# A change to a kernel

A Trainium2 kernel in raw Bass for eight cores. Each change is traced through the code before it is run; then its result is given, and at the end why.

## The kernel

This version passes the check below. Parts that the changes do not touch are left out, as marked.

~~~python
import concourse.bass as bass
from concourse import mybir
from contextlib import ExitStack
fp32 = mybir.dt.float32
f32r = mybir.dt.float32r
bf16 = mybir.dt.bfloat16
ALU = mybir.AluOpType
ACT = mybir.ActivationFunctionType
AX = mybir.AxisListType
NCORES = 8
H = 16
def flamingo_rows(nc, x, ctxT, wq, wk, wv, wo, cols, rows, Wr, W1, W2, b2, out):
    D = b2.shape[1]
    E = b2.shape[0]
    DK = D // H
    KT = D // 128
    ST = x.shape[1] // D
    S = 128 * ST
    F = W1.shape[2] // KT
# ... lines 20 to 24 left out
    NCH = 4
# ... lines 26 to 29 left out
    TN = -(-T // TP)
# ... lines 31 to 34 left out
    HR_ = DK * SLOTS
    MAX_HI, MAX_LO = NB, SLOTS + NB
    HG = 2
    NG = H // HG
    GP = 128 // (HG * DK)
    STRIP = 32
    VC = DK + 1
    PAR = 128 // (HG * STRIP)
    STEPS = -(-TN // PAR)
    PR = 4
    BK, BQ, BV, B1 = 0, KT, 2 * KT, 3 * KT
    NCOLS = 3 * KT + E * FT
    BO, BR, GX, GF = 0, D, D + E, D + E + 1
    NROWS = D + E + 2
    def tile_rows(n):
        return min(TP, T - n * TP)
    def step_tiles(step):
        return range(PAR * step, min(PAR * step + PAR, TN))
    def chunk(c):
        return slice(CHUNK[c], CHUNK[c + 1])
# ... lines 55 to 58 left out
    with ExitStack() as es:
        def buf(stack, name, shape, dt=fp32):
            return stack.enter_context(nc.sbuf_tensor(name, shape, dt))
        sems = {}
        def S_(name):
            if name not in sems:
                sems[name] = es.enter_context(nc.semaphore(name))
            return sems[name]
        psum = es.enter_context(nc.psum_tensor("psum", [128, 8 * 512], fp32))
# ... lines 68 to 74 stand in the diff
        ident = cols_c[:, NCOLS:NCOLS + 128]
        rows_b = buf(es, "rows_b", [128, NROWS])
        tg = buf(es, "tg", [128, 2])
        x_sb = buf(es, "x_sb", [128, ST, D])
        xn = buf(es, "xn", [128, ST, D])
        xT_hi = buf(es, "xT_hi", [128, KT, S], f32r)
        xT_lo = buf(es, "xT_lo", [128, KT, S], f32r)
# ... lines 82 to 84 left out
        rstd = buf(es, "rstd", [128, ST])
        neg_half = buf(es, "neg_half", [128, ST])
        wo_hi = buf(es, "wo_hi", [128, KT, D], f32r)
        wo_lo = buf(es, "wo_lo", [128, KT, D], f32r)
        wr_raw = buf(es, "wr_raw", [128, KT, E])
        wr_hi = buf(es, "wr_hi", [128, KT, E], f32r)
# ... lines 91 to 111 stand in the diff
        cT_lo = buf(early, "cT_lo", [128, KT, TW], f32r)
        kp = [buf(early, f"kp_{n}", [128, KT, TW], f32r) for n in ("hi", "lo")]
        qp = [buf(early, f"qp_{n}", [128, KT, S], f32r) for n in ("hi", "lo")]
        w_raw = {n: buf(early, f"w{n}_raw", [128, KT, D]) for n in "kqvo"}
        w_hi = {n: buf(early, f"w{n}_hi", [128, KT, D], f32r) for n in "kqv"}
        w_lo = {n: buf(early, f"w{n}_lo", [128, KT, D], f32r) for n in "kqv"}
        w_hi["o"], w_lo["o"] = wo_hi, wo_lo
        early_bytes = 5 * KT * TW * 4 + 2 * KT * S * 4 + 10 * KT * D * 4
        early.close()
        w1_raw = [buf(es, f"w1_raw{i}", [128, KT, F]) for i in range(2)]
        w2_raw = [buf(es, f"w2_raw{i}", [128, FT, D]) for i in range(2)]
        w1 = [[buf(es, "w1_hi0", [128, KT, F], f32r), buf(es, "w1_lo0", [128, KT, F], f32r)]]
        w2 = [[buf(es, "w2_hi0", [128, FT, D], f32r), buf(es, "w2_lo0", [128, FT, D], f32r)]]
        left = early_bytes - 8 * KT * F * 4
        buf(es, "rest_of_projections", [128, left // 4 + 256])
        NKEEP = 1
        HR = 4
# ... lines 129 to 134 stand in the diff
        w2.append([buf(es, "w2_hi1", [128, FT, D], f32r), buf(es, "w2_lo1", [128, FT, D], f32r)])
        y_keep = [buf(es, f"y_keep{e}", [128, ST, D]) for e in range(NKEEP)]
        r_sb = [buf(es, f"r_sb{i}", [128, S]) for i in range(HR)]
        h_hi = [buf(es, f"h_hi{i}", [128, S], f32r) for i in range(HR)]
        h_lo = [buf(es, f"h_lo{i}", [128, S], f32r) for i in range(HR)]
        JOBS = [("x",), ("k", 0, 0), ("k", 1, 0), ("q",), ("k", 0, 1), ("v", 0), ("v", 1), ("k", 0, 2), ("k", 0, 3),
# ... lines 141 to 143 left out
        job_at = {job: i for i, job in enumerate(JOBS)}
        LOWS = [job for job in JOBS if job[0] != "v"]
        low_at = {job: i for i, job in enumerate(LOWS)}
        def wait_low(eng, job):
            eng.wait_ge(S_("low_made"), low_at[job] + 1)
        def stack_k(eng, g, first, end, done):
            m, hp = divmod(g, GP)
            eng.wait_ge(S_("rows_set"), g + 2)
            for j in range(NB):
                eng.dma_start(k_st[j:128:SLOTS, g, CHUNK[first]:CHUNK[end]].bitcast(fp32),
                              kp[KPARTS[j]][hp:128:GP, m, CHUNK[first]:CHUNK[end]].bitcast(fp32))\
                   .then_inc(S_(done), 16)
        def stack_q(eng, m):
            eng.wait_ge(S_("rows_set"), 1)
            for j in range(NB):
                eng.dma_start(q_st[j:128:SLOTS, GP * m:GP * m + GP, :].bitcast(fp32),
# ... lines 160 to 165 left out
        def ring_bank(job):
            return bank[4 + job_at[job] % RING]
        UNITS = ST * NCH
        LEAD, TURN_AFTER = 4, 2
        def units(g, first, end):
            order = [(st, c) for c in range(NCH) for st in range(ST)]
            return [("unit", g, *u, i) for i, u in enumerate(order)][first:end] if g < NG else []
# ... lines 173 to 205 stand in the diff
            eng.wait_ge(S_(f"c_hi{c}"), 1)
            eng.tensor_tensor(cT_lo[:, :, chunk(c)], raw_chunk(c), cT_hi[:, :, chunk(c)].bitcast(fp32),
                              ALU.subtract).then_inc(S_(f"c_lo{c}"), 1)
        SPLIT_STEPS = 2
        def split_maxima(eng):
            return [
                lambda: eng.tensor_copy(mpad[:, :, :, MAX_HI], mx[:, :, :]),
                lambda: eng.tensor_tensor(mpad[:, :, :, MAX_LO], mx[:, :, :], mpad[:, :, :, MAX_HI].bitcast(fp32),
                                          ALU.subtract)]
        LAG_V = 1
# ... lines 216 to 226 stand in the diff
        GATES_AT = 18
        ADD_AT = {max(GATES_AT + 5 + e, 0 if e < NKEEP else (e + 1) * FT + LAG + 1): e for e in range(E - 1)}
        def expert_out(e, i):
            return bank[(3, 1)[i]][:, 0:D] if e == E - 1 else bank[2 + e % 2][:, D * i:D * i + D]
        def hi_piece(e, q):
            dst = (w1 if q < PIECES // 2 else w2)[e % 2][0]
            src = (w1_raw if q < PIECES // 2 else w2_raw)[e % 2]
            n = KT * F // (PIECES // 2)
            o = q % (PIECES // 2) * n
            return [t.rearrange("p a b -> p (a b)")[:, o:o + n] for t in (dst, src)]
        def lo_part(e, q):
            dst, raw = hi_piece(e, q)
            n = KT * F // (PIECES // 2)
            o = q % (PIECES // 2) * n
            lo = (w1 if q < PIECES // 2 else w2)[e % 2][1].rearrange("p a b -> p (a b)")[:, o:o + n]
            return lo, raw, dst
        def wait_lo(eng, e, second):
            if e == 0:
                eng.wait_ge(S_("we_lo_first"), LO_PIECES if second else LO_PIECES // 2)
            else:
                eng.wait_ge(S_("we_lo"), (e - 1) * PIECES + (PIECES if second else PIECES // 2))
# ... lines 248 to 253 left out
        with nc.Block() as block:
            @block.sync
            def _(eng):
# ... lines 257 to 276 left out
                eng.dma_start(cols_c[:, :], cols).then_inc(S_("cols_in"), 16)
# ... lines 278 to 281 left out
                eng.dma_start(rows_b[:, :], rows.broadcast_to([128, NROWS])).then_inc(S_("late_in"), 16)
# ... lines 283 to 308 left out
                for g in range(GP, NG):
# ... lines 310 to 314 left out
                for g in range(NG):
                    for c in range(0, NCH, NCH // 2):
                        wait_k(eng, g, c)
                for e in range(E):
                    load_expert(e)
                for i in range(ST):
                    eng.wait_ge(S_("x_added"), ST * E + i + 1)
# ... lines 322 to 324 left out
            def _(eng):
# ... lines 326 to 328 left out
                eng.memset(carry[:, :, :, 1:E].rearrange("p a i e -> p (a i) e"), 1.0).then_inc(S_("gate_consts"), 1)
                eng.memset(carry[:, :, :, 0:1].rearrange("p a i e -> p (a i e)"), 0.0).then_inc(S_("gate_consts"), 1)
                for k in range(E):
# ... lines 332 to 334 left out
                eng.memset(v_sb[:, :, :, DK:VC].rearrange("p n h c -> p (n h c)"), 1.0).then_inc(S_("v_init"), 1)
# ... lines 336 to 343 left out
                def weight_lo(n):
                    eng.wait_ge(S_(f"w{n}_hi"), 1)
                    eng.tensor_tensor(w_lo[n][:, :, :], w_raw[n][:, :, :], w_hi[n][:, :, :].bitcast(fp32),
                                      ALU.subtract).then_inc(S_(f"w{n}_split"), 1)
                inverse_deviation(0)
                weight_lo("v")
                ctx_lo(eng, 3)
# ... lines 351 to 357 stand in the diff
                weight_lo("o")
                def expert_lo(e, q):
                    dst, raw, hi = lo_piece(e, q)
                    eng.wait_ge(S_("we_hi"), e * PIECES + (q + 1) * PIECES // LO_PIECES)
                    eng.tensor_tensor(dst, raw, hi.bitcast(fp32), ALU.subtract).then_inc(S_("we_lo_first"), 1)
                for g in range(1, NG):
                    eng.wait_ge(S_("mx_made"), g + 1)
                    for i, step in enumerate(split_maxima(eng)):
# ... lines 366 to 370 left out
                eng.wait_ge(S_("gate_consts"), 3 + E)
# ... lines 372 to 374 left out
            def _(eng):
                def weight_hi(n):
                    eng.wait_ge(S_(f"w{n}_in"), 16)
                    eng.activation(w_hi[n][:, :, :], w_raw[n][:, :, :], ACT.Copy).then_inc(S_(f"w{n}_hi"), 1)
                def ctx_hi(c):
                    eng.wait_ge(S_(f"ctx_in{c}"), 16)
                    eng.activation(cT_hi[:, :, chunk(c)], raw_chunk(c), ACT.Copy).then_inc(S_(f"c_hi{c}"), 1)
                def evacuate(job):
# ... lines 383 to 385 left out
                    if job[0] == "x":
                        eng.activation(xT_hi[:, :, :].rearrange("p k s -> p (k s)"), src, ACT.Copy)\
                           .then_inc(S_("proj_read"), 1)
                    elif job[0] == "v":
# ... lines 390 to 392 left out
                        eng.activation(
                            v_sb[0:r, tiles[0]:tiles[-1] + 1, :, 0:DK].rearrange("p n h c -> p (n h) c"),
                            src[0:r, 0:D * len(tiles)].rearrange("p (n c) -> p n c", c=DK), ACT.Copy)\
                           .then_inc(S_("proj_read"), 1)
                    else:
# ... lines 398 to 400 left out
                        else:
                            places = [(S * m, S, qp[0][:, m, :], BQ + m) for m in range(KT)]
                        for o, w, dst, b in places:
                            last = eng.activation(dst, src[:, o:o + w], ACT.Identity, bias=cols_c[:, b:b + 1])
# ... lines 405 to 425 left out
                eng.activation(wr_hi[:, :, :], wr_raw[:, :, :], ACT.Copy).then_inc(S_("wr_hi"), 1)
                for n in range(2, 7):
                    evacuate(("v", n))
                def expert_hi(e, q):
                    dst, raw = hi_piece(e, q)
                    eng.wait_ge(S_(f"w{1 if q < PIECES // 2 else 2}_in{e % 2}"), (e // 2 + 1) * 16)
                    if e >= 2:
                        eng.wait_ge(S_("h_made" if q < PIECES // 2 else "y_made"), (e - 1) * FT)
# ... lines 434 to 446 stand in the diff
                        gs = g * STEPS + step
                        eng.wait_ge(S_("scores_made"), gs + 1)
                        tiles = step_tiles(step)
                        r = tile_rows(tiles[0])
                        for h in range(HG):
                            eng.activation(prob[gs % PR][0:r, 0:len(tiles), h, :],
# ... lines 453 to 468 stand in the diff
                def keep(e):
                    eng.wait_ge(S_("y_made"), (e + 1) * FT)
                    eng.activation(y_keep[e][:, :, :].rearrange("p i d -> p (i d)"), bank[2 + e % 2], ACT.Copy)\
                       .then_inc(S_("y_kept"), 1)
                for j in range(NH):
                    e, f = j // FT, j % FT
                    eng.wait_ge(S_("h_made"), j + 1)
                    if j % 2 == 0:
                        if j >= HR:
                            eng.wait_ge(S_("y_made"), j - HR + 1)
                        eng.activation(h_hi[j % HR][:, :], bank[4 + j % 4][:, 0:S], ACT.Relu,
                                       bias=cols_c[:, B1 + j:B1 + j + 1]).then_inc(S_("h_hi_even"), 1)
                    if j >= HR:
                        eng.wait_ge(S_("h_split"), j - HR + 1)
                    eng.activation(r_sb[j % HR][:, :], bank[4 + j % 4][:, 0:S], ACT.Relu,
                                   bias=cols_c[:, B1 + j:B1 + j + 1]).then_inc(S_("relu_made"), 1)
                    if e + 1 < E:
# ... lines 486 to 489 left out
            def _(eng):
                def row_stats(n):
# ... lines 492 to 499 left out
                    eng.tensor_scalar(vpe[:, :], mv[:, :, 1], EPS, None, ALU.add).then_inc(S_("var_made"), 1)
                def normalise(n):
                    eng.wait_ge(S_("rstd_made"), n + 1)
                    for i in range(ST):
                        eng.tensor_scalar(xn[:, i, :], x_sb[:, i, :], mv[:, i, 0:1], rstd[:, i:i + 1],
                                          ALU.subtract, ALU.mult).then_inc(S_("xn_made"), 1)
                def low_part(job):
                    src = ring_bank(job)
                    eng.wait_ge(S_("proj_read"), job_at[job] + 1)
                    if job[0] == "x":
                        last = eng.tensor_tensor(xT_lo[:, :, :].rearrange("p k s -> p (k s)"), src,
                                                 xT_hi[:, :, :].rearrange("p k s -> p (k s)").bitcast(fp32),
                                                 ALU.subtract)
                    else:
                        if job[0] == "k":
                            _, m, c = job
                            places = [(0, width(c), kp[1][:, m, chunk(c)], kp[0][:, m, chunk(c)], BK + m)]
                        else:
                            places = [(S * m, S, qp[1][:, m, :], qp[0][:, m, :], BQ + m) for m in range(KT)]
                        for o, w, dst, hi, b in places:
                            last = eng.scalar_tensor_tensor(dst, src[:, o:o + w], cols_c[:, b:b + 1],
                                                            hi.bitcast(fp32), ALU.add, ALU.subtract)
                    last.then_inc(S_("low_made"), 1)
# ... lines 523 to 533 left out
                eng.tensor_tensor(w_lo["k"][:, :, :], w_raw["k"][:, :, :], w_hi["k"][:, :, :].bitcast(fp32),
                                  ALU.subtract).then_inc(S_("wk_split"), 1)
                low_part(("x",))
                eng.wait_ge(S_("wq_hi"), 1)
                eng.tensor_tensor(w_lo["q"][:, :, :], w_raw["q"][:, :, :], w_hi["q"][:, :, :].bitcast(fp32),
                                  ALU.subtract).then_inc(S_("wq_split"), 1)
                ctx_hi(1)
                ctx_lo(eng, 1)
                low_part(("k", 0, 0))
                low_part(("k", 1, 0))
                low_part(("q",))
                ctx_lo(eng, 2)
                low_part(("k", 0, 1))
                ctx_hi(3)
                def prepare_routes():
                    eng.wait_ge(S_("tanh_made"), 1)
                    eng.wait_ge(S_("wr_hi"), 1)
                    eng.tensor_tensor(wr_lo[:, :, :], wr_raw[:, :, :], wr_hi[:, :, :].bitcast(fp32), ALU.subtract)\
                       .then_inc(S_("wr_split"), 1)
                    eng.tensor_scalar(br_half[:, :], rows_b[:, BR:BR + E], 0.5, None, ALU.mult)\
                       .then_inc(S_("br_halved"), 1)
                def maximum(g, st, c, u):
                    item = ("unit", g, st, c, u)
                    eng.wait_ge(S_("slot_made"), pos_of[item] + 1)
                    if u == 0 and g >= 2:
                        eng.wait_ge(S_("mx_made"), g - 1)
                    eng.tensor_reduce(mx2[:, g % 2, st, :, c],
                                      slot_of(item).rearrange("p (h t) -> p h t", h=HG)[:, :, 0:real_width(c)],
                                      AX.X, ALU.max).then_inc(S_("slot_read"), 1)
                    if u == UNITS - 1:
                        eng.wait_ge(S_("slot_read"), pos_of[item] + 1)
                        if g > 1:
                            eng.wait_ge(S_("late_m_step"), (g - 1) * SPLIT_STEPS)
                        eng.tensor_reduce(mx[:, :, :], mx2[:, g % 2, :, :, :], AX.X, ALU.max).then_inc(S_("mx_made"), 1)
                    if g == 0 and u == UNITS - 1:
                        eng.wait_ge(S_("mx_made"), 1)
                        eng.wait_ge(S_("mpad_zero"), 1)
                        for i, step in enumerate(split_maxima(eng)):
                            step().then_inc(S_("m_step"), 1)
                            if i + 1 < SPLIT_STEPS:
                                eng.wait_ge(S_("m_step"), i + 1)
                def maxima_in(g):
                    item = ("turn", g)
                    eng.wait_ge(S_("slot_made"), pos_of[item] + 1)
                    eng.tensor_tensor(q_st[:, g, :], slot_of(item)[:, 0:S], q_st[:, g, :].bitcast(fp32), ALU.add)\
# ... lines 579 to 624 stand in the diff
                           .then_inc(S_("residual_made"), 1)
                    READ[kind](*more)
                eng.wait_ge(S_("o_projected"), 1)
                eng.wait_ge(S_("residual_made"), 1)
                eng.scalar_tensor_tensor(x_sb[:, :, :].rearrange("p i d -> p (i d)"), bank[2], tg[:, 0:1],
                                         xn[:, :, :].rearrange("p i d -> p (i d)"), ALU.mult, ALU.add)\
# ... lines 631 to 634 left out
                for k in range(KT):
                    eng.wait_ge(S_("y_hi"), k + 1)
                    eng.tensor_tensor(xT_lo[:, k, :], bank[k][:, 0:S], xT_hi[:, k, :].bitcast(fp32), ALU.subtract)\
                       .then_inc(S_("y_lo"), 1)
                def expert_lo(e, q):
                    dst, raw, hi = lo_part(e, q)
                    eng.wait_ge(S_("we_hi"), e * PIECES + q + 1)
                    eng.tensor_tensor(dst, raw, hi.bitcast(fp32), ALU.subtract).then_inc(S_("we_lo"), 1)
                def hidden_parts(j):
# ... lines 644 to 649 left out
                    if e + 1 < E:
# ... lines 651 to 659 left out
                    eng.tensor_tensor(h_lo[j % HR][:, :], r_sb[j % HR][:, :], h_hi[j % HR][:, :].bitcast(fp32),
                                      ALU.subtract).then_inc(S_("h_split"), 1)
                def gate_steps():
                    step = S_("gate_step")
                    rank_top = ranked[:, :, 0:1].broadcast_to([128, ST, E])
                    eng.wait_ge(S_("logits_turned"), 1)
                    eng.wait_ge(S_("br_halved"), 1)
                    eng.scalar_tensor_tensor(xs[:, :, :], bank[1][:, 0:ST * E].rearrange("p (i e) -> p i e", i=ST), 0.5,
                                             br_half[:, :].rearrange("p (a e) -> p a e", a=1)
                                             .broadcast_to([128, ST, E]), ALU.mult, ALU.add).then_inc(step, 1)
# ... lines 670 to 675 left out
                    eng.tensor_tensor(powers[:, 0, :, :], ranked[:, :, :], rank_top, ALU.subtract).then_inc(step, 1)
# ... lines 677 to 682 left out
                    eng.wait_ge(S_("gate_consts"), 3 + E)
                    eng.tensor_tensor_scan(sums[:, :, :, :].rearrange("p a i e -> p (a i e)"),
                                           carry[:, :, :, :].rearrange("p a i e -> p (a i e)"),
                                           powers[:, :, :, :].rearrange("p a i e -> p (a i e)"), 0.0,
                                           ALU.mult, ALU.add).then_inc(step, 1)
                    yield
                    eng.wait_ge(step, 6)
                    eng.tensor_tensor(mean[:, :, :], sums[:, 0, :, :], size_r[:, :, :], ALU.mult).then_inc(step, 1)
                    yield
                    eng.wait_ge(step, 7)
                    eng.tensor_tensor(z2[:, :, :], mean[:, :, :], sums[:, 0, :, :], ALU.mult).then_inc(step, 1)
# ... lines 694 to 699 left out
                    eng.tensor_scalar(zz[:, :, :], zz[:, :, :], 1.0, 0.0, ALU.add, ALU.max).then_inc(step, 1)
                    yield
                    eng.wait_ge(step, 10)
                    eng.tensor_tensor(z2[:, :, :], zz[:, :, :], size_r[:, :, :], ALU.mult).then_inc(step, 1)
# ... lines 704 to 707 left out
                    eng.tensor_tensor(tau_k[:, :, :], mean[:, :, :], root[:, :, :], ALU.subtract).then_inc(step, 1)
# ... lines 709 to 716 left out
                    eng.tensor_tensor(tau[:, :, :], tau[:, :, :], ranked[:, :, 0:1], ALU.add).then_inc(step, 1)
# ... lines 718 to 727 left out
                    eng.tensor_reduce(total[:, :, :], z2[:, :, :], AX.X, ALU.add).then_inc(step, 1)
                    yield
                    eng.wait_ge(step, 18)
                    eng.reciprocal(total[:, :, :], total[:, :, :]).then_inc(step, 1)
# ... lines 732 to 741 left out
                    eng.tensor_scalar(gate[:, :, :], gate[:, :, :], tg[:, 1:2], None, ALU.mult).then_inc(step, 1)
# ... lines 743 to 747 left out
                def copy_gates():
                    eng.wait_ge(S_("gates_turned"), 1)
                    eng.tensor_copy(gT[:, :], bank[1][0:E, 0:S]).then_inc(S_("gT_made"), 1)
# ... lines 751 to 768 left out
                for j in range(NH):
                    hidden_parts(j)
                    if j == 1:
                        eng.wait_ge(S_("routed"), 1)
                        eng.tensor_copy(gT[:, :], bank[0][0:E, 0:S]).then_inc(S_("logits_copied"), 1)
# ... lines 774 to 780 left out
                for i in range(ST):
                    if i < ST - 1:
                        eng.wait_ge(S_("last_rows"), i + 1)
                    else:
                        eng.wait_ge(S_("y_made"), E * FT)
                    add_expert(E - 1, i, expert_out(E - 1, i))
            @block.tensor
            def _(eng):
                def stay_warm(n, dst, rows):
                    for _ in range(n):
                        last = eng.matmul(dst[:, 0:rows.shape[1]], rows[:, 0:128], rows, start=True, stop=True)
                    return last
# ... lines 793 to 800 left out
                def project(job):
                    at = job_at[job]
                    dst = ring_bank(job)
# ... lines 804 to 807 left out
                    if job[0] == "k":
# ... lines 809 to 811 left out
                        last = three(dst[:, 0:width(c)],
                                     lambda a, k: (w_hi, w_lo)[a]["k"][:, k, 128 * m:128 * m + 128],
                                     lambda a, k: (cT_hi, cT_lo)[a][:, k, chunk(c)])
                    elif job[0] == "x":
                        eng.wait_ge(S_("cols_in"), 16)
                        for i in range(ST):
                            eng.wait_ge(S_("xn_made"), i + 1)
                            for k in range(KT):
                                last = eng.transpose(dst[:, S * k + 128 * i:S * k + 128 * i + 128],
                                                     xn[:, i, 128 * k:128 * k + 128], ident[:, :])
                    elif job[0] == "q":
                        eng.wait_ge(S_("wq_split"), 1)
                        wait_low(eng, ("x",))
                        for m in range(KT):
                            last = three(dst[:, S * m:S * m + S],
                                         lambda a, k: (w_hi, w_lo)[a]["q"][:, k, 128 * m:128 * m + 128],
                                         lambda a, k: (xT_hi, xT_lo)[a][:, k, :], clear=(m == 0))
                    else:
# ... lines 830 to 834 left out
                        for t, n in enumerate(range(2 * job[1], min(2 * job[1] + 2, TN))):
                            r = tile_rows(n)
                            last = three(dst[0:r, D * t:D * t + D],
# ... lines 838 to 840 left out
                def wait_slot(item):
                    if slot_needs(item) > 0:
                        eng.wait_ge(S_("slot_read"), slot_needs(item))
                def max_unit(g, st, c, u):
                    item = ("unit", g, st, c, u)
                    if u == 0:
                        wait_q(eng, g // GP)
                    if u == 0 or g == 0 and st == 0:
                        wait_k(eng, g, c)
                    wait_slot(item)
                    for h in range(HG):
                        rows = slice(HR_ * h, HR_ * h + HR_)
                        last = eng.matmul(slot_of(item)[:, 512 * h:512 * h + width(c)],
                                          q_st[rows, g, 128 * st:128 * st + 128], k_st[rows, g, chunk(c)],
                                          start=True, stop=True)
# ... lines 856 to 862 stand in the diff
                        eng.wait_ge(S_("late_m_step"), g * SPLIT_STEPS)
                    wait_slot(item)
                    for i in range(ST):
                        last = eng.matmul(slot_of(item)[:, 128 * i:128 * i + 128],
# ... lines 867 to 890 stand in the diff
                    max_unit(*units(g, u, u + 1)[0][1:])
                def first_keys():
                    for a, b in ((0, 0), (0, 1), (1, 0)):
                        if a:
                            eng.wait_ge(S_("wk_split"), 1)
# ... lines 896 to 900 left out
                        for m in range(KT):
                            for k in range(KT):
                                last = eng.matmul(ring_bank(("k", m, 0))[:, 0:width(0)],
                                                  (w_hi, w_lo)[a]["k"][:, k, 128 * m:128 * m + 128],
                                                  (cT_hi, cT_lo)[b][:, k, chunk(0)], start=(k == 0 and not a and not b),
                                                  stop=(k == KT - 1 and a == 1), skip_group_check=True)
# ... lines 907 to 909 left out
                stay_warm(WARM_KEYS, bank[0], warm_bf[:, :])
# ... lines 911 to 933 left out
                project(("v", 5))
                turn_max(0)
                unit_at(1, 2)
                project(("v", 6))
                unit_at(1, 3)
# ... lines 939 to 945 stand in the diff
                            last = eng.matmul(score_bank(gs, h)[0:tile_rows(n), S * t:S * t + S],
                                              k_st[rows, g, n * TP:n * TP + tile_rows(n)], q_st[rows, g, :],
                                              start=(t == 0), stop=True, skip_group_check=True)
                    last.then_inc(S_("scores_made"), 1)
                def weigh_v(gs):
                    g, step = divmod(gs, STEPS)
                    if step == 0 and g:
                        eng.wait_ge(S_("o_copied"), g)
                    eng.wait_ge(S_("exp_made"), HG * (gs + 1))
                    for n in step_tiles(step):
                        for h in range(HG):
                            o = STRIP * (HG * (n % PAR) + h)
                            last = eng.matmul(pv_acc[o:o + VC, 0:S], v_sb[0:tile_rows(n), n, g * HG + h, :],
                                              prob[gs % PR][0:tile_rows(n), n % PAR, h, :],
# ... lines 960 to 969 stand in the diff
                                              (wo_hi, wo_lo)[c][:, k, :],
                                              start=(k == 0 and i == 0 and (a, c) == (0, 0)),
                                              stop=(k == KT - 1 and a == 1), skip_group_check=True)
                    return last
                eng.wait_ge(S_("proj_read"), NJ)
                for gs in range(NG * STEPS):
                    g, step = divmod(gs, STEPS)
                    if step == 0:
                        eng.wait_ge(S_("slot_read"), pos_of["turn", g] + 1)
                    scores(gs)
                    for item in ITEMS[g][step][0]:
                        MAKE[item[0]](*item[1:])
                    for done in PV_AFTER[gs]:
# ... lines 983 to 997 stand in the diff
                for i in range(ST):
                    eng.wait_ge(S_("xn_made"), ST + i + 1)
                    for k in range(KT):
                        last = eng.transpose(bank[k][:, 128 * i:128 * i + 128], xn[:, i, 128 * k:128 * k + 128],
                                             ident[:, :])
                        if i == ST - 1:
                            last.then_inc(S_("y_turned"), 1)
                def hidden(j):
# ... lines 1006 to 1011 left out
                    for n, (k, a, c) in enumerate(passes):
                        if j == 0:
                            eng.wait_ge(S_("y_lo" if c else "y_hi"), k + 1)
                        last = eng.matmul(bank[4 + j % 4][:, 0:S], w1[e % 2][a][:, k, 128 * f:128 * f + 128],
                                          (xT_hi, xT_lo)[c][:, k, :], start=(n == 0), stop=(n == len(passes) - 1),
                                          skip_group_check=True)
                    last.then_inc(S_("h_made"), 1)
                def expert_rows(j):
# ... lines 1020 to 1028 left out
                    for i in range(ST):
                        for a, c in ((0, 0), (0, 1), (1, 0)):
                            last = eng.matmul(expert_out(e, i),
                                              (h_hi, h_lo)[a][j % HR][:, 128 * i:128 * i + 128],
                                              w2[e % 2][c][:, f, :],
                                              start=(f == 0 and (i == 0 or e == E - 1) and (a, c) == (0, 0)),
                                              stop=(f == FT - 1 and (a, c) == (1, 0)), skip_group_check=True)
# ... lines 1036 to 1073 left out
def kernel(**inputs):
# ... lines 1075 to 1079 left out
    B, S, D = x.shape
    E, F = a["L0_ffn_b1"].shape
    DK = D // H
# ... lines 1083 to 1089 left out
        lead, (rows, n) = w.shape[:-2], w.shape[-2:]
        return np.moveaxis(w.reshape(*lead, rows // 128, 128, n), -3, -2).reshape(*lead, 128, rows // 128 * n)
    def by_chunk(c):
        n = c.shape[1]
        w = (n + n % 2) // 4 // 2 * 2
        first = n + n % 2 - 3 * w
# ... lines 1096 to 1124 left out
~~~

## The check

Each version is built for the chip and then run in the instruction-level simulator with its race detector on. The run must end, and the outputs must be finite and agree with the reference within bounds. A version can fail by a data race, a semaphore race, a deadlock, NaN or inf, wrong values, a read of memory that it has not written, or a refusal by the build. The simulator fills memory that was never written with NaN and refuses most reads of bytes that still belong to an earlier tile. The race detector takes semaphore waits and drains, with what follows from them, as order. Queue order serves between TensorE's matmuls and transposes, except in the row-tile case below; on another engine it does not order a compute instruction's write after an earlier compute instruction's read, whatever the distance. It also counts as data races, when nothing orders them, two engines on one PSUM bank and 32-partition quadrant, reads included; two matmuls from different row tiles of one tiling mode into one bank and quadrant; and two Pool instructions in which different Q7 cores both read or both write the same 16 partitions, the cores being counted from each operand's start partition. A wait on an engine's compute instruction covers its earlier compute instructions. Most reads of SBUF or PSUM bytes last written under another tensor's name are refused, padding included.

## Change 1, to the kernel above

~~~diff
--- before.py
+++ after.py
@@ -68,7 +68,8 @@
         bank = [psum[:, 512 * i:512 * i + 512] for i in range(8)]
         slot = [psum[:, 0:1024], psum[:, 1024:2048]]
         pv_acc = bank[7]
-        fold = buf(es, "fold", [128, HG * STRIP])
+        fold_v = buf(es, "fold_v", [128, HG, DK])
+        fold_sum = buf(es, "fold_sum", [128, HG, DK])
         ident_r = buf(es, "ident_r", [128, 128], f32r)
         warm_bf = buf(es, "warm_bf", [128, 128], bf16)
         cols_c = buf(es, "cols_c", [128, NCOLS + 128])
@@ -91,21 +92,20 @@
         wr_lo = buf(es, "wr_lo", [128, KT, E], f32r)
         b2_sb = buf(es, "b2_sb", [E, D])
         v_sb = buf(es, "v_sb", [128, TN, H, VC])
-        o_sb = buf(es, "o_sb", [128, S])
-        a_st = buf(es, "a_st", [128, ST, D])
         aT_hi = buf(es, "aT_hi", [128, KT, S], f32r)
         aT_lo = buf(es, "aT_lo", [128, KT, S], f32r)
         mx2 = buf(es, "mx2", [128, 2, ST, HG, NCH])
         mx = buf(es, "mx", [128, ST, HG])
         mpad = buf(es, "mpad", [128, ST, HG, HR_], f32r)
-        rec = buf(es, "rec", [128, ST, HG])
+        rec = buf(es, "rec", [128, S])
+        divided = buf(es, "divided", [128, S])
         xs, zz, z2, gate, mean, tau_k, root, size_r, half_c = [
             buf(es, n, [128, ST, E]) for n in ("xs", "zz", "z2", "gate", "mean", "tau_k", "root", "size_r", "half_c")]
         ranked = buf(es, "ranked", [128, ST, E])
         powers, sums, carry = [buf(es, n, [128, 2, ST, E]) for n in ("powers", "sums", "carry")]
         br_half = buf(es, "br_half", [128, E])
         tau, total = [buf(es, n, [128, ST, 1]) for n in ("tau", "total")]
-        gT = buf(es, "gT", [E, S])
+        gT = rec[0:E, :]
         early = ExitStack()
         ctx_raw = buf(early, "ctx_raw", [128, KT * TW])
         cT_hi = buf(early, "cT_hi", [128, KT, TW], f32r)
@@ -129,6 +129,8 @@
         att = ExitStack()
         k_st = buf(att, "k_st", [128, NG, TW], f32r)
         q_st = buf(att, "q_st", [128, NG, S], f32r)
+        NO = NG - 1
+        o_sb = buf(att, "o_sb", [128, NO, S])
         prob = [buf(att, f"prob{i}", [128, PAR, HG, S]) for i in range(PR)]
         att.close()
         w1.append([buf(es, "w1_hi1", [128, KT, F], f32r), buf(es, "w1_lo1", [128, KT, F], f32r)])
@@ -173,33 +175,45 @@
         def with_turn(g, more):
             return more + units(g + 1, 0, TURN_AFTER) + [("turn", g)] + units(g + 1, TURN_AFTER, LEAD)
         PRO = with_turn(0, units(0, 0, UNITS))
-        ITEM_PLAN = ((1, 1), (0, 1), (0, 0), (1, 0), (1, 1), (1, 0), (1, 1))
-        NORM_AT, TURNED_AT = 2, 5
+        ITEM_PLAN = ((1, 0), (1, 0), (1, 1), (0, 1), (1, 0), (1, 1), (1, 0))
+        FOLD_AT = (1, 3)
+        QUARTER = S // GP
         GK = NG // KT
         def group_items(g):
-            queue = with_turn(g + 1, units(g + 1, LEAD, UNITS)) if g + 1 < NG else []
+            queue = units(g + 1, LEAD, UNITS) + (units(g + 2, 0, TURN_AFTER) or [None] * TURN_AFTER) \
+                + [("turn", g + 1)] + units(g + 2, TURN_AFTER, LEAD) if g + 1 < NG else []
             steps = []
             for first, second in ITEM_PLAN:
-                steps.append((queue[:first], queue[first:first + second]))
-                queue = queue[first + second:]
+                here, queue = queue[:first + second], queue[first + second:]
+                steps.append(([item for item in here[:first] if item], [item for item in here[first:] if item]))
             assert not queue
-            if g:
-                steps[NORM_AT][0].insert(0, ("output", g - 1))
-                if g % GK == 0:
-                    steps[TURNED_AT][1].append(("attn", g // GK - 1))
+            if g == NG - 1:
+                for k in range(KT):
+                    steps[FOLD_AT[k]][0].append(("fold", k))
             return steps
         ITEMS = [group_items(g) for g in range(NG)]
         THROUGH = PRO + [item for steps in ITEMS for first, second in steps for item in first + second] \
-            + [("output", NG - 1), ("attn", KT - 1)]
+            + [("last", NG - 1)]
         pos_of = {item: i for i, item in enumerate(THROUGH)}
-        LAST_OUTPUT = pos_of["output", NG - 1]
+        LAST_FOLD = pos_of["last", NG - 1]
+        def folded(k):
+            return range(GK * k, min(GK * k + GK, NG - 1))
+        FIRST_FOLD = pos_of["fold", 0]
         def slot_of(item):
-            return slot[0] if pos_of[item] >= LAST_OUTPUT else slot[pos_of[item] % 2]
+            return slot[pos_of[item] % 2]
+        def slot_needs(item):
+            return pos_of[item] - 1
+        def sums_and_values(item, w):
+            own = bank[item[1]] if item[0] == "fold" else bank[0]
+            return own[:, 0:w], own[:, 256:256 + w]
+        LAST_BANKS = [4 + (HG * (NG - 1) * STEPS + i) % 3 for i in range(3)]
+        LAST_BANKS.insert(1, 3)
         def score_bank(gs, h):
+            if gs >= (NG - 1) * STEPS:
+                return bank[LAST_BANKS[(HG * (gs - (NG - 1) * STEPS) + h) % 4]]
             return bank[4 + (HG * gs + h) % 3]
-        def slot_needs(item):
-            p = pos_of[item]
-            return p if p >= LAST_OUTPUT else p - 1
+        def exps_before(gs):
+            return HG * (gs - 1) if gs > (NG - 1) * STEPS else HG * gs - 1
         def raw_chunk(c):
             return ctx_raw[:, KT * CHUNK[c]:KT * CHUNK[c + 1]].rearrange("p (k t) -> p k t", k=KT)
         def ctx_lo(eng, c):
@@ -216,11 +230,11 @@
         PV_AFTER = [[gs - LAG_V] if gs >= LAG_V else [] for gs in range(NG * STEPS)]
         PIECES = 8
         LO_PIECES = 4
-        W_FIRST = 2
+        W_FIRST, W_STEPS = 2, (2, 5)
         LO_FIRST = NG - LO_PIECES
         NH = E * FT
         LAG = 3
-        WARM_START, WARM_KEYS, WARM_TURN, WARM_NORM, WARM_SPLIT = 80, 6, 7, 32, 4
+        WARM_START, WARM_KEYS, WARM_COPY, WARM_TURN, WARM_NORM, WARM_SPLIT = 80, 6, 2, 8, 32, 4
         ROUTE_AT = 5
         GATE_STEPS = 22
         ROOT_STEP = 11
@@ -351,7 +365,12 @@
                 set_rows(1)
                 eng.wait_ge(S_("cols_in"), 16)
                 eng.tensor_copy(ident_r[:, :], ident[:, :]).then_inc(S_("ident_made"), 1)
-                eng.tensor_tensor(fold[:, :], ident[:, 0:HG * STRIP], ident[:, HG * STRIP:128], ALU.add)\
+                of_tile = [ident[:, HG * STRIP * n:HG * STRIP * (n + 1)].rearrange("p (h c) -> p h c", h=HG)
+                           for n in range(PAR)]
+                eng.tensor_tensor(fold_v[:, :, :], of_tile[0][:, :, 0:DK], of_tile[1][:, :, 0:DK], ALU.add)\
+                   .then_inc(S_("ident_made"), 1)
+                eng.tensor_tensor(fold_sum[:, :, :], of_tile[0][:, :, DK:VC].broadcast_to([128, HG, DK]),
+                                  of_tile[1][:, :, DK:VC].broadcast_to([128, HG, DK]), ALU.add)\
                    .then_inc(S_("ident_made"), 1)
                 for g in range(2, NG):
                     set_rows(g)
@@ -434,13 +453,9 @@
                     eng.activation(dst, raw, ACT.Copy).then_inc(S_("we_hi"), 1)
                 def copy_output(g):
                     eng.wait_ge(S_("pv_step"), (g + 1) * STEPS)
-                    if g:
-                        eng.wait_ge(S_("slot_made"), pos_of["output", g - 1] + 1)
-                    eng.activation(o_sb[:, :], pv_acc[:, 0:S], ACT.Copy).then_inc(S_("o_copied"), 1)
-                def attn_hi(k):
-                    eng.wait_ge(S_("slot_made"), pos_of["attn", k] + 1)
-                    eng.activation(aT_hi[:, k, :], slot_of(("attn", k))[:, 0:S], ACT.Identity,
-                                   bias=cols_c[:, BV + k:BV + k + 1]).then_inc(S_("attn_hi"), 1)
+                    if g >= NO:
+                        eng.wait_ge(S_("slot_made"), pos_of["fold", (g - NO) // GK] + 1)
+                    eng.activation(o_sb[:, g % NO, :], pv_acc[:, 0:S], ACT.Copy).then_inc(S_("o_copied"), 1)
                 piece = 0
                 for g in range(NG):
                     for step in range(STEPS):
@@ -453,16 +468,12 @@
                                            score_bank(gs, h)[0:r, 0:S * len(tiles)]
                                            .rearrange("p (n s) -> p n s", s=S), ACT.Exp, scale=float(DK) ** -0.5)\
                                .then_inc(S_("exp_made"), 1)
-                        for item in ITEMS[g][step][1]:
-                            if item[0] == "attn":
-                                attn_hi(item[1])
                         if g and step == LAG_V - 1:
                             copy_output(g - 1)
-                        if g >= W_FIRST and step % 2 == 0 and piece < PIECES:
+                        if g >= W_FIRST and step in W_STEPS and piece < PIECES:
                             expert_hi(0, piece)
                             piece += 1
                 copy_output(NG - 1)
-                attn_hi(KT - 1)
                 for k in range(KT):
                     eng.wait_ge(S_("y_turned"), k + 1)
                     eng.activation(xT_hi[:, k, :], bank[k][:, 0:S], ACT.Copy).then_inc(S_("y_hi"), 1)
@@ -579,46 +590,48 @@
                        .then_inc(S_("slot_read"), 1)
                     if g == 0:
                         prepare_routes()
-                def divide(g):
-                    item = ("output", g)
+                def parts_of_attn(k, rows):
+                    eng.tensor_scalar(aT_hi[rows, k, :], divided[rows, :], cols_c[rows, BV + k:BV + k + 1], None, ALU.add)\
+                       .then_inc(S_("attn_hi"), 1)
+                def low_of_attn(k, rows):
+                    eng.scalar_tensor_tensor(aT_lo[rows, k, :], divided[rows, :], cols_c[rows, BV + k:BV + k + 1],
+                                             aT_hi[rows, k, :].bitcast(fp32), ALU.add, ALU.subtract)\
+                       .then_inc(S_("slot_read"), 1)
+                def divide(k):
+                    item = ("fold", k)
+                    rows = slice(0, HG * DK * len(folded(k)))
+                    eng.wait_ge(S_("sums_made"), k + 1)
+                    sums, values = sums_and_values(item, S)
+                    eng.reciprocal(rec[rows, :], sums[rows, :]).then_inc(S_("rec_made"), 1)
+                    eng.wait_ge(S_("rec_made"), k + 1)
                     eng.wait_ge(S_("slot_made"), pos_of[item] + 1)
-                    turned = slot_of(item)[:, 0:ST * HG * STRIP].rearrange("p (i h c) -> p i h c", i=ST, h=HG)
-                    eng.reciprocal(rec[:, :, :], turned[:, :, :, DK]).then_inc(S_("rec_made"), 1)
-                    eng.wait_ge(S_("rec_made"), g + 1)
-                    eng.tensor_tensor(
-                        a_st[:, :, g * HG * DK:(g + 1) * HG * DK].rearrange("p i (h c) -> p i h c", h=HG),
-                        turned[:, :, :, 0:DK],
-                        rec[:, :, :].rearrange("p i (h a) -> p i h a", a=1).broadcast_to([128, ST, HG, DK]),
-                        ALU.mult).then_inc(S_("slot_read"), 1)
-                def attn_lo(k):
-                    item = ("attn", k)
+                    eng.tensor_tensor(divided[rows, :], values[rows, :], rec[rows, :], ALU.mult)\
+                       .then_inc(S_("o_divided"), 1)
+                    eng.wait_ge(S_("o_divided"), k + 1)
+                    parts_of_attn(k, rows)
                     eng.wait_ge(S_("attn_hi"), k + 1)
-                    eng.scalar_tensor_tensor(aT_lo[:, k, :], slot_of(item)[:, 0:S], cols_c[:, BV + k:BV + k + 1],
-                                             aT_hi[:, k, :].bitcast(fp32), ALU.add, ALU.subtract)\
-                       .then_inc(S_("slot_read"), 1)
-                def maximum_at(g, u):
-                    maximum(*units(g, u, u + 1)[0][1:])
-                maximum_at(0, 0)
-                maximum_at(0, 1)
-                low_part(("k", 0, 2))
-                maximum_at(0, 2)
-                low_part(("k", 0, 3))
-                maximum_at(0, 3)
-                low_part(("k", 1, 1))
-                maximum_at(0, 4)
-                maximum_at(0, 5)
-                low_part(("k", 1, 2))
-                maximum_at(0, 6)
-                low_part(("k", 1, 3))
-                maximum_at(0, 7)
-                for u in range(TURN_AFTER):
-                    maximum_at(1, u)
-                maxima_in(0)
-                for u in range(TURN_AFTER, LEAD):
-                    maximum_at(1, u)
-                READ = dict(unit=maximum, turn=maxima_in, output=divide, attn=attn_lo)
+                    low_of_attn(k, rows)
+                def divide_last(g):
+                    item = ("last", g)
+                    w = HG * DK
+                    rows = slice(w * (g % GK), w * (g % GK) + w)
+                    eng.wait_ge(S_("sums_made"), KT + 1)
+                    sums, values = sums_and_values(item, QUARTER)
+                    eng.reciprocal(rec[:, 0:QUARTER], sums).then_inc(S_("rec_made"), 1)
+                    eng.wait_ge(S_("rec_made"), KT + 1)
+                    eng.wait_ge(S_("slot_made"), pos_of[item] + 1)
+                    for n in range(GP):
+                        of = slice(w * n, w * n + w)
+                        eng.tensor_tensor(divided[rows, QUARTER * n:QUARTER * n + QUARTER],
+                                          values[of, :], rec[of, 0:QUARTER], ALU.mult)\
+                           .then_inc(S_("o_divided"), 1)
+                    eng.wait_ge(S_("o_divided"), KT + GP)
+                    parts_of_attn(KT - 1, rows)
+                    eng.wait_ge(S_("attn_hi"), KT + 1)
+                    low_of_attn(KT - 1, rows)
+                READ = dict(unit=maximum, turn=maxima_in, fold=divide, last=divide_last)
                 for kind, *more in THROUGH[len(PRO):]:
-                    if (kind, *more) == ("output", NG - 1):
+                    if (kind, *more) == ("last", NG - 1):
                         eng.scalar_tensor_tensor(
                             xn[:, :, :], rows_b[:, BO:BO + D].rearrange("p (a d) -> p a d", a=1)
                             .broadcast_to([128, ST, D]), tg[:, 0:1], x_sb[:, :, :], ALU.mult, ALU.add)\
@@ -856,7 +869,7 @@
                     last.then_inc(S_("slot_made"), 1)
                 def turn_max(g):
                     item = ("turn", g)
-                    eng.wait_ge(S_("ident_made"), 2)
+                    eng.wait_ge(S_("ident_made"), 3)
                     if g == 0:
                         eng.wait_ge(S_("m_step"), SPLIT_STEPS)
                     else:
@@ -867,24 +880,32 @@
                                           mpad[:, i, :, :].rearrange("p h r -> p (h r)"), ident_r[:, :],
                                           start=True, stop=True)
                     last.then_inc(S_("slot_made"), 1)
-                def turn_output(g):
-                    item = ("output", g)
+                def fold_output(k):
+                    item = ("fold", k)
+                    sums, values = sums_and_values(item, S)
+                    eng.wait_ge(S_("slot_read"), FIRST_FOLD)
+                    for dst, fold, done in ((sums, fold_sum, S_("sums_made")), (values, fold_v, S_("slot_made"))):
+                        for n, g in enumerate(folded(k)):
+                            eng.wait_ge(S_("o_copied"), g + 1)
+                            w = HG * DK
+                            last = eng.matmul(dst[w * n:w * n + w, :],
+                                              fold[:, :, :].rearrange("p h c -> p (h c)"), o_sb[:, g % NO, :],
+                                              start=True, stop=True, skip_group_check=True)
+                        last.then_inc(done, 1)
+                def fold_last(g):
+                    item = ("last", g)
+                    sums, values = sums_and_values(item, QUARTER)
+                    eng.wait_ge(S_("slot_read"), FIRST_FOLD + 1)
                     eng.wait_ge(S_("o_copied"), g + 1)
-                    wait_slot(item)
-                    w = HG * STRIP
-                    for i in range(ST):
-                        last = eng.matmul(slot_of(item)[:, w * i:w * i + w], o_sb[:, 128 * i:128 * i + 128],
-                                          fold[:, :], start=True, stop=True)
-                    last.then_inc(S_("slot_made"), 1)
-                def turn_attn(k):
-                    item = ("attn", k)
-                    eng.wait_ge(S_("slot_read"), pos_of["output", GK * k + GK - 1] + 1)
-                    wait_slot(item)
-                    for i in range(ST):
-                        last = eng.transpose(slot_of(item)[:, 128 * i:128 * i + 128],
-                                             a_st[:, i, 128 * k:128 * k + 128], ident[:, :])
-                    last.then_inc(S_("slot_made"), 1)
-                MAKE = dict(unit=max_unit, turn=turn_max, output=turn_output, attn=turn_attn)
+                    for dst, fold, done in ((sums, fold_sum, S_("sums_made")), (values, fold_v, S_("slot_made"))):
+                        for n in range(GP):
+                            w = HG * DK
+                            last = eng.matmul(dst[w * n:w * n + w, :],
+                                              fold[:, :, :].rearrange("p h c -> p (h c)"),
+                                              o_sb[:, g % NO, QUARTER * n:QUARTER * n + QUARTER],
+                                              start=True, stop=True, skip_group_check=True)
+                        last.then_inc(done, 1)
+                MAKE = dict(unit=max_unit, turn=turn_max, fold=fold_output)
                 eng.wait_ge(S_("warm_set"), 1)
                 stay_warm(WARM_START, bank[0], warm_bf[:, :])
                 def unit_at(g, u):
@@ -939,7 +960,7 @@
                 def scores(gs):
                     g, step = divmod(gs, STEPS)
                     if gs:
-                        eng.wait_ge(S_("exp_made"), HG * gs - 1)
+                        eng.wait_ge(S_("exp_made"), exps_before(gs))
                     for t, n in enumerate(step_tiles(step)):
                         for h in range(HG):
                             rows = slice(HR_ * h, HR_ * h + HR_)
@@ -960,10 +981,11 @@
                                               start=(n < PAR), stop=(n >= TN - PAR))
                     last.then_inc(S_("pv_step"), 1)
                 def out_project(k):
-                    eng.wait_ge(S_("attn_hi"), k + 1)
+                    whole = k < KT - 1
+                    eng.wait_ge(S_("attn_hi"), k + 1 if whole else KT + 1)
                     for a, c in ((0, 0), (0, 1), (1, 0)):
                         if a == 1:
-                            eng.wait_ge(S_("slot_read"), pos_of["attn", k] + 1)
+                            eng.wait_ge(S_("slot_read"), pos_of["fold", k] + 1 if whole else LAST_FOLD + 1)
                         for i in range(ST):
                             last = eng.matmul(bank[2][:, D * i:D * i + D],
                                               (aT_hi, aT_lo)[a][:, k, 128 * i:128 * i + 128],
@@ -983,15 +1005,14 @@
                         weigh_v(done)
                     for item in ITEMS[g][step][1]:
                         MAKE[item[0]](*item[1:])
-                eng.wait_ge(S_("slot_read"), LAST_OUTPUT)
                 eng.wait_ge(S_("wo_split"), 1)
                 for gs in range(sum(PV_AFTER, [])[-1] + 1, NG * STEPS):
                     weigh_v(gs)
                 warm_rows = wo_hi[:, 0, :]
-                turn_output(NG - 1)
+                stay_warm(WARM_COPY, bank[3], warm_rows)
+                fold_last(NG - 1)
                 for k in range(KT - 1):
                     out_project(k)
-                turn_attn(KT - 1)
                 stay_warm(WARM_TURN, bank[3], warm_rows)
                 out_project(KT - 1).then_inc(S_("o_projected"), 1)
                 stay_warm(WARM_NORM, bank[3], warm_rows)
~~~

### Trace

1. The diff, hunk by hunk.
 - `fold` becomes `fold_v` and `fold_sum`, each `[128, HG, DK]`.
 - `a_st` goes. `rec` becomes `[128, S]`, `divided` is new, and `gT` becomes a view of `rec`.
 - `o_sb` moves into `att` as `[128, NO, S]`.
 - The item plan changes. The items `output`/`attn` become `fold`/`last`; `sums_and_values` puts them in banks 0 and 1. `score_bank` adds bank 3 for the last group, with `exps_before`.
 - Constants `W_STEPS` and `WARM_COPY` are added, and `WARM_TURN` changes.
 - GpSimd builds the two fold matrices, so `ident_made` reaches 3.
 - ScalarE: `copy_output` writes `o_sb[:, g % NO]`, and `attn_hi` leaves this engine.
 - VectorE: `divide`, `divide_last`, `parts_of_attn`, `low_of_attn`.
 - TensorE: `fold_output`, `fold_last`, new waits in `out_project`, a new tail.

2. Sizes. `bank[2][:, D * i:D * i + D]` for ST tiles and `STEPS` of 7 (the plan has seven entries) fit D = 256, S = 256, ST = 2, KT = 2. Then DK = 16, GP = 4, NG = 8, GK = 4, PAR = 2, VC = 17, NO = 7, QUARTER = 64. The SBUF total cannot be formed, because TW and F are not printed. Outside `att` the change removes `a_st` (2048 B), `gT` (1024 B) and `o_sb` (1024 B) and adds about 2 KiB plus a second fold matrix; `att` gains 7168 B.

3. Fold matrices. `of_tile[n]` is 64 columns of the identity, split as h = 2, c = 32. `fold_v[p,h,c]` is 1 where p = 64n + 32h + c with c < 16. `fold_sum` is 1 where p = 64n + 32h + 16, for every c. These are the strips that `weigh_v` writes, at partition `STRIP * (HG * (n % PAR) + h)`, with the sum in row 16. A matmul therefore gives 32 output rows, values or repeated sums. The contraction is sound. `turn_max` waits for `ident_made` 3, which covers all three writes, and it precedes every fold on TensorE.

4. Plan counts. For g < 7 the queue has 4 units, two units or None entries, a turn and two more units, nine entries while g + 2 < 8. `ITEM_PLAN` sums to 1+1+2+1+1+2+1 = 9. For g = 6 it is 4 + 2 None + 1 + 0 = 7, which nine slots drain. For g = 7 it is empty, and folds 0 and 1 go in at steps 1 and 3. The assert holds.

5. Can the last group's scores in bank 3 meet an unread slot? Bank 3 belongs to `slot[1]`. At gs = 49 the loop waits `slot_read` for `pos_of["turn", 7] + 1`, and turn 7 is the last item before the folds, so every slot has been read. `LAST_BANKS` is: 98 % 3 = 2, so 6, 4, 5, and with the insert 6, 3, 4, 5. gs = 49 uses banks 6 and 3 and waits for 97 exps; bank 6 was last read by gs = 47, done at 96. gs = 50 uses 4 and 5 and waits for 98, which covers gs = 48. gs = 51 reuses 6 and 3 and waits for 100, which covers gs = 49. This rotation is closed.

6. `o_sb` reuse. Slot 0 is rewritten by `copy_output(7)`, which waits `slot_made` for fold 0. `fold_output(0)` raises `slot_made` on its last values matmul, after all reads of slots 0 to 3. Fold 1 reads groups 4, 5, 6 and waits for `o_copied` up to 7; `copy_output(6)` is issued by ScalarE at g = 7 step 0 behind `pv_step` 49, and `weigh_v(48)` is issued at gs = 49. No cycle appears.

7. Bank entry for the folds. `fold_output` waits `slot_read >= FIRST_FOLD`, so no earlier reader is left in banks 0 and 1. `fold_last` waits for `FIRST_FOLD + 1`, which is fold 0's `low_of_attn`, so bank 0 is free of fold 0's readers by then.

8. Inside one fold: do the sums and the values share a bank? `own = bank[item[1]]` and `return own[:, 0:w], own[:, 256:256 + w]`. A bank is 512 fp32 columns, 2 KiB. Sums occupy columns 0 to 255 and values columns 256 to 511 of the same bank, on the same partitions: `dst[w * n:w * n + w, :]` with w = 32, n = 0 to 3, so all four quadrants for fold 0.

9. Order within fold 0. TensorE runs four sums matmuls, the last with `sums_made` += 1, then four values matmuls, the last with `slot_made` += 1. Between them stands only `o_copied` (g + 1), already met, which says nothing of VectorE. VectorE runs `eng.wait_ge(S_("sums_made"), k + 1)`, then `eng.reciprocal(rec[rows, :], sums[rows, :])`, and waits for `slot_made` only after `rec_made`. Is the reciprocal's read of bank 0 ordered against the values matmuls' writes to bank 0? The read follows the sums matmuls only. The values matmuls do not wait for `rec_made`, and the read does not wait for `slot_made`. Nothing orders the two. The columns are disjoint, but the Trainium skill's PSUM page says that a different address in the same bank and quadrant still collides, TensorE writing against VectorE reading included, and the check counts that pair as a data race.

10. The same pattern recurs in fold 1 (bank 1, three quadrants) and in `fold_last`, where four values matmuls in bank 0 follow `sums_made` KT + 1 while VectorE reads `sums` at once. So the overlap is unordered in all three folds, on every schedule.

11. Remaining places. `divide` has each of its own write-to-read pairs behind a wait: `rec_made`, `o_divided`, `attn_hi`. `divide_last` counts `o_divided` to KT + GP = 6, and 1 + 1 + 4 = 6. `out_project(1)` waits `attn_hi` 3 and `slot_read` `LAST_FOLD + 1`. `stay_warm(WARM_COPY, bank[3], ...)` comes after `weigh_v(55)` has waited for all 112 exps, so bank 3 has no reader. `divide_last` moves rows from quadrant n to quadrant 3; its two inputs start in the same quadrant, one in PSUM and one in SBUF, and the Trainium skill does not give a rule against the moved output. `gT` as a view of `rec` is written only in the expert phase, after the division.

12. Weighing. Layout, counts, bank rotation and slot reuse hold. The early `sums_made` signal lets VectorE read a bank that TensorE is still writing in the same quadrants, with no wait between. That is certain under the detector and comes first at fold 0. A build refusal over space is only possible, since its total cannot be formed. The forecast is a data race through a PSUM bank conflict.

Verdict before the run: it fails with a data race (chance of passing: 4 in 100).

### Result

The version deadlocked.

~~~text
DeadlockException: Deadlock detected!
simulate(): machine quiescent with 23 timeline(s) still parked — deadlock:
  core 0 I-1859: parked on SemWait { wait: SyncWait { sync_type: semaphore, id: 184, ant_name: Some("slot_read"), wait_mode: sem_ge_imm, wait_value: Some(1), wait_reg: None }, receive_overhead_ns: 29 }
  core 0 I-215: parked on SemWait { wait: SyncWait { sync_type: semaphore, id: 148, ant_name: Some("wo_hi"), wait_mode: sem_ge_imm, wait_value: Some(1), wait_reg: None }, receive_overhead_ns: 35 }
  core 0 I-299: parked on SemWait { wait: SyncWait { sync_type: semaphore, id: 156, ant_name: Some("proj_made"), wait_mode: sem_ge_imm, wait_value: Some(10), wait_reg: None }, receive_overhead_ns: 8 }
[cut]
~~~

## Trying a fix

The printed list is cut. It shows waits for `slot_read` 1, `wo_hi` 1 and `proj_made` 10. The first is `wait_slot` of the third unit: position 2, and `slot_needs` gives 1. The change deletes VectorE's prologue with `divide` and `attn_lo`: `maximum_at`, five `low_part` calls and `maxima_in(0)`. `READ` begins at `THROUGH[len(PRO):]`, so no engine reads the items of `PRO`: TensorE parks at position 2, VectorE at a later item. ScalarE likely holds the `proj_made` wait and GpSimd the `wo_hi` wait, both downstream. A repair must restore those reads in their order, before `READ`. Step 9's bank race lies behind this deadlock, and again in `divide_last`; both reciprocals must wait for `slot_made`, which keeps the layout.

~~~diff
--- before.py
+++ after.py
@@ -602,8 +602,8 @@
                     rows = slice(0, HG * DK * len(folded(k)))
                     eng.wait_ge(S_("sums_made"), k + 1)
+                    eng.wait_ge(S_("slot_made"), pos_of[item] + 1)
                     sums, values = sums_and_values(item, S)
                     eng.reciprocal(rec[rows, :], sums[rows, :]).then_inc(S_("rec_made"), 1)
                     eng.wait_ge(S_("rec_made"), k + 1)
-                    eng.wait_ge(S_("slot_made"), pos_of[item] + 1)
                     eng.tensor_tensor(divided[rows, :], values[rows, :], rec[rows, :], ALU.mult)\
                        .then_inc(S_("o_divided"), 1)
@@ -617,8 +617,8 @@
                     rows = slice(w * (g % GK), w * (g % GK) + w)
                     eng.wait_ge(S_("sums_made"), KT + 1)
+                    eng.wait_ge(S_("slot_made"), pos_of[item] + 1)
                     sums, values = sums_and_values(item, QUARTER)
                     eng.reciprocal(rec[:, 0:QUARTER], sums).then_inc(S_("rec_made"), 1)
                     eng.wait_ge(S_("rec_made"), KT + 1)
-                    eng.wait_ge(S_("slot_made"), pos_of[item] + 1)
                     for n in range(GP):
                         of = slice(w * n, w * n + w)
@@ -630,4 +630,24 @@
                     eng.wait_ge(S_("attn_hi"), KT + 1)
                     low_of_attn(KT - 1, rows)
+                def maximum_at(g, u):
+                    maximum(*units(g, u, u + 1)[0][1:])
+                maximum_at(0, 0)
+                maximum_at(0, 1)
+                low_part(("k", 0, 2))
+                maximum_at(0, 2)
+                low_part(("k", 0, 3))
+                maximum_at(0, 3)
+                low_part(("k", 1, 1))
+                maximum_at(0, 4)
+                maximum_at(0, 5)
+                low_part(("k", 1, 2))
+                maximum_at(0, 6)
+                low_part(("k", 1, 3))
+                maximum_at(0, 7)
+                for u in range(TURN_AFTER):
+                    maximum_at(1, u)
+                maxima_in(0)
+                for u in range(TURN_AFTER, LEAD):
+                    maximum_at(1, u)
                 READ = dict(unit=maximum, turn=maxima_in, fold=divide, last=divide_last)
                 for kind, *more in THROUGH[len(PRO):]:
~~~

The restored calls read every item of `PRO` in order, so `slot_read` reaches each count TensorE waits for, and the keys' low parts are made. Both fold reads now follow the last values matmul. TensorE raises `slot_made` without waiting for the reciprocal, so the moved waits close no cycle. Reuse of `rec`, `divided` and `o_sb` stands behind waits. The remaining risk is a fault in a left-out line that the deadlock hid. Chance of passing: 85 in 100.

The patched version passed the check.

The run confirms the restored reads and the moved waits together; the patched version was not run on a chip. The patch cures the deadlock. No run tested the `slot_made` hunks alone, so the bank race rests on the code. They give up the overlap of each reciprocal with the values matmuls, and leave the `sums_made` waits redundant. `sums_and_values` is another place to mend, with separate banks and waits to match.

## Why change 1 failed

A wait needs its increments: a producer that waits for a slot to be read depends on a reader for every earlier item that counts. That rule comes from `slot_needs` and the `slot_read` increments. Before the change VectorE's explicit calls covered `PRO`, and the loop began where they ended. The same deletion took five `low_part` calls, so `low_made` would also have stopped at 5 of its 10 counts. The waits are ordinary semaphore waits, so a chip would hang too; the Trainium skill's hang page lists an unsatisfiable set of waits as a usual cause.

The trace in hindsight. Step 1 listed VectorE's new functions but not the deleted calls, and no later step visited `for kind, *more in THROUGH[len(PRO):]:`. Step 12's "counts, bank rotation and slot reuse hold" assumed that the prologue items still had readers. Comparing the removed `maximum_at(0, 0)` with that slice would have shown the gap. Steps 5 and 7 likewise treated `slot_read` totals as reachable.

The bank conflict of steps 8 to 10 is sound by the code and the page that step 9 names, but no run showed it: the failing version stops before any fold, and the patched version makes each reciprocal wait for the values matmuls. Step 12's claim that it comes first is false, and so is the forecast of a data race.

Step 2 also errs: two fold matrices of 128 B per partition equal the old `fold` of 256 B. Under its shapes, space outside `att` falls by 2064 B.

To carry over. When a change rewrites a block of helper functions, list the calls deleted with it, and check that every item still produced has a consumer that raises the semaphore its producer waits for, and that no remaining wait needs a count that only a deleted call raised.
